# A change to a kernel

A Trainium2 kernel in raw Bass for eight cores. Each change is traced through the code before it is run; then its result is given, and at the end why.

## The inputs

The reference program's inputs, by name, type and shape, before any split over the cores:

~~~text
L0_attn_x: float32 [16, 256, 256]
L0_attn_Wq: float32 [256, 2048]
L0_attn_bq: float32 [2048]
L0_attn_Wk: float32 [256, 128]
L0_attn_bk: float32 [128]
L0_attn_Wv: float32 [256, 128]
L0_attn_bv: float32 [128]
L0_attn_Wo: float32 [2048, 256]
L0_attn_bo: float32 [256]
L0_ffn_SU_ug: float32 [256]
L0_ffn_SU_dp: float32 [1024]
L0_ffn_Wscale_ug: float32 [2048]
L0_ffn_Wscale_dp: float32 [256]
L0_ffn_W_up: float32 [1024, 256]
L0_ffn_W_gate: float32 [1024, 256]
L0_ffn_W_down: float32 [256, 1024]
L1_attn_Wqkv: float32 [256, 768]
L1_attn_Wo: float32 [256, 256]
L1_ffn_W_up: float32 [1024, 256]
L1_ffn_W_gate: float32 [1024, 256]
L1_ffn_W_down: float32 [256, 1024]
L2_attn_Wc: float32 [256, 64]
L2_attn_bc: float32 [64]
L2_attn_Wcq: float32 [64, 256]
L2_attn_bcq: float32 [256]
L2_attn_Wqr: float32 [64, 128]
L2_attn_bqr: float32 [128]
L2_attn_Wckv: float32 [256, 64]
L2_attn_bckv: float32 [64]
L2_attn_Wck: float32 [64, 256]
L2_attn_bck: float32 [256]
L2_attn_Wkr: float32 [256, 128]
L2_attn_bkr: float32 [128]
L2_attn_Wv: float32 [64, 256]
L2_attn_bv: float32 [256]
L2_attn_Wo: float32 [256, 256]
L2_attn_bo: float32 [256]
L2_ffn_w1: float32 [704, 256]
L2_ffn_w2: float32 [704, 256]
L2_ffn_w3: float32 [256, 704]
L3_attn_wq: float32 [256, 256]
L3_attn_wk: float32 [64, 256]
L3_attn_wv: float32 [64, 256]
L3_attn_wo: float32 [256, 256]
L3_ffn_lut: float32 [16]
L3_ffn_gate_idx: int32 [688, 256]
L3_ffn_up_idx: int32 [688, 256]
L3_ffn_down_idx: int32 [256, 688]
~~~

## The kernel

This version passes the check below. Parts that the changes do not touch are left out, as marked.

~~~python
from contextlib import ExitStack
from dataclasses import dataclass, field
from typing import Callable
import numpy as np
import concourse.bass as bass
import concourse.mybir as mybir
from concourse.alu_op_type import AluOpType as ALU
F32 = mybir.dt.float32
F32R = mybir.dt.float32r
BF16 = mybir.dt.bfloat16
I32 = mybir.dt.int32
U8 = mybir.dt.uint8
# ... lines 13 to 17 left out
TOK = 256
TILES = TOK // P
DIM = 256
DC = DIM // P
# ... lines 22 to 25 left out
def wait(eng, sem, per, b, k):
    if per * b + k > 0:
        eng.wait_ge(sem, per * b + k)
# ... lines 29 to 31 left out
class Memory:
# ... lines 33 to 38 left out
    def sem(self, name):
        if not self.sems:
            self.ctx.callback(self.clear_semaphores)
        self.sems.append(self.nc.alloc_semaphore(f"{self.name}_{name}"))
# ... lines 43 to 46 left out
class Region:
    def __init__(self, ap):
        self.ap, self.taken = ap, 0
    def take(self, *shape, dt=F32):
        size = int(np.prod(shape))
        view = self.ap[:, self.taken:self.taken + size]
        self.taken += size
        assert self.taken <= self.ap.shape[1], (self.taken, self.ap.shape)
        if dt is not F32:
            view = view.bitcast(dt)
        if len(shape) == 1:
            return view
        axes = "abcde"[:len(shape)]
        return view.rearrange(f"p ({' '.join(axes)}) -> p {' '.join(axes)}", **dict(zip(axes, shape)))
class Room:
    def __init__(self, nc, base, name, first, size):
        self.nc, self.base, self.name, self.at, self.end = nc, base, name, first, first + size
    def take(self, *shape, dt=F32, name=""):
        tensor = self.nc.alloc_sbuf_tensor_at(f"{self.name}{name}_{self.at}", [P, *shape], dt, offset=self.base + 4 * self.at)
        self.at += -(-int(np.prod(shape)) // 8) * 8
        assert self.at <= self.end, (self.name, name, self.at, self.end)
        return tensor[:]
@dataclass(eq=False)
class Stage:
    schedule: list
    sync: Callable
    tensor: Callable
    scalar: Callable
    vector: Callable
    gpsimd: Callable
    leaves: dict = field(default_factory=dict)
def nothing(eng):
# ... lines 79 to 81 left out
def bring(order, stage, steps, behind):
    taken = [(stage, step, k) for step, k in steps]
    for step in taken:
        order.remove(step)
    at = order.index(behind) + 1
    order[at:at] = taken
def perform(nc, stages, order):
# ... lines 89 to 92 left out
    with nc.Block() as block:
        @block.sync
        def _(sp):
            play({stage: stage.sync(sp) for stage in stages})
        @block.tensor
        def _(pe):
            play({stage: stage.tensor(pe) for stage in stages})
        @block.scalar
        def _(act):
            play({stage: stage.scalar(act) for stage in stages})
        @block.vector
        def _(dve):
            play({stage: stage.vector(dve) for stage in stages})
        @block.gpsimd
        def _(pool):
# ... lines 108 to 110 left out
def share(slot, slots, count):
    return range(slot * count // slots, (slot + 1) * count // slots)
# ... lines 113 to 127 left out
class SplitWeights(Preparation):
    def __init__(self, nc, m, name, pieces, plain=(), ring=2, after=None, raw=None, within=None, start=0):
        self.nc, self.pieces, self.plain, self.RING, self.after, self.within, self.start = nc, pieces, plain, ring, after, within, start
# ... lines 131 to 134 left out
        self.hi_done, self.lo_done = m.sem(f"{name}_hi_done"), m.sem(f"{name}_lo_done")
# ... lines 136 to 138 left out
    def load(self, sp, i):
        if i >= self.RING:
            sp.wait_ge(self.lo_done, i + 1 - self.RING)
        sp.dma_start(self.raw_of(i), self.pieces[i][0]).then_inc(self.loaded[i % self.RING], 16)
    def load_ahead(self, sp):
        for i in range(self.RING):
            self.load(sp, i)
    def load_plain(self, sp):
        for target, source in self.plain:
            sp.dma_start(target, source).then_inc(self.plain_loaded, 16)
    def round_hi(self, act, i):
        if i == 0 and self.after is not None:
            self.after(act)
        act.wait_ge(self.loaded[i % self.RING], 16 * (i // self.RING + 1))
        self.nc.scalar.copy(self.pieces[i][1], self.raw_of(i)).then_inc(self.hi_done, 1)
    def rest_lo(self, dve, i):
        dve.wait_ge(self.hi_done, i + 1)
        dve.tensor_tensor(self.pieces[i][2], self.raw_of(i), f32(self.pieces[i][1]), ALU.subtract).then_inc(self.lo_done, 1)
    def due(self, slot, slots):
        within = self.within or early(slots)
        return share(slot - self.start, within - self.start, len(self.pieces)) if self.start <= slot < within else ()
    def all_split(self, eng):
        eng.wait_ge(self.lo_done, len(self.pieces))
    def all_plain(self, eng):
        eng.wait_ge(self.plain_loaded, 16 * len(self.plain))
    def sync(self, sp, slot, slots):
        if slot == 0:
            if self.after is not None:
                self.after(sp)
            self.load_plain(sp)
        for i in self.due(slot, slots):
            self.load(sp, i)
    def scalar(self, act, slot, slots):
        for i in self.due(slot, slots):
            self.round_hi(act, i)
    def vector(self, dve, slot, slots):
        for i in self.due(slot, slots):
            self.rest_lo(dve, i)
        if slot == slots - 1:
            dve.wait_ge(self.lo_done, len(self.pieces))
class OpeningWeights(SplitWeights):
# ... lines 180 to 194 stand in the diff
        self.nc.scalar.copy(self.pieces[i][1], self.raw_of(i)).then_inc(self.hi_done, 1)
class AbsoluteSums(Preparation):
    RING = 3
    def __init__(self, m, name, matrices, raw, sums, after):
        self.halves, self.raw, self.sums, self.after = [], raw, sums, after
        for source in matrices:
            size = int(np.prod(source.shape[1:])) // 2
            self.halves += [flat(source)[:, 0:size], flat(source)[:, size:2 * size]]
        self.loaded = [m.sem(f"{name}_loaded{i}") for i in range(self.RING)]
        self.summed = m.sem(f"{name}_summed")
    def raw_of(self, k):
        return self.raw[:, k % self.RING, 0:self.halves[k].shape[1]]
    def all_summed(self, eng):
        eng.wait_ge(self.summed, len(self.halves))
    def load(self, sp):
        self.after(sp)
        for k, source in enumerate(self.halves):
            if k >= self.RING:
# ... lines 213 to 219 stand in the diff
class TernaryScales(Preparation):
    def __init__(self, m, name, counts, sums, sums_ready, scales, halves, total):
        self.counts, self.sums, self.sums_ready, self.scales, self.halves, self.total = counts, sums, sums_ready, scales, halves, total
        self.ones = m.sb(f"{name}_ones", [P, P])
        self.both = m.sb(f"{name}_both", [P, len(counts)])
        self.set_up, self.totalled, self.added = m.sem(f"{name}_set_up"), m.sem(f"{name}_totalled"), m.sem(f"{name}_added")
        self.scaled, self.halved = m.sem(f"{name}_scaled"), m.sem(f"{name}_halved")
    def tensor(self, pe, slot, slots):
        if slot == 1:
            self.sums_ready(pe)
            pe.wait_ge(self.set_up, 1)
            pe.matmul(self.total, self.ones[:], self.sums, start=True, stop=True).then_inc(self.totalled, 1)
    def vector(self, dve, slot, slots):
        if slot == 0:
            dve.memset(self.ones[:], 1.0).then_inc(self.set_up, 1)
        if slot == 2:
# ... lines 236 to 243 left out
            for sign, factor in enumerate((0.5, -0.5)):
                dve.tensor_scalar(self.halves[:, sign], self.scales, factor, None, ALU.mult).then_inc(self.halved, 1)
        if slot == slots - 1:
            dve.wait_ge(self.halved, 2)
class TernaryWeights(Preparation):
    RING = 2
    def __init__(self, m, name, matrices, raw, below, after):
        self.matrices, self.raw, self.below, self.after = matrices, raw, below, after
        self.loaded = [m.sem(f"{name}_loaded{i}") for i in range(self.RING)]
        self.compared, self.done = m.sem(f"{name}_compared"), m.sem(f"{name}_done")
        self.count = 2 * len(matrices)
# ... lines 255 to 266 left out
    def vector(self, dve, slot, slots):
        for i in share(slot, slots, self.count):
            _, ternary, half, minus_half = self.matrices[i // 2]
# ... lines 270 to 278 left out
        if slot == slots - 1:
            dve.wait_ge(self.done, self.count)
class LookedUpWeights:
# ... lines 282 to 296 left out
        self.lut, self.lut_loaded, self.chunks = lut, lut_loaded, chunks
# ... lines 298 to 312 left out
        self.count = 8 * (len(chunks) + 1) + 4
        self.until = 0
    def begin(self, fraction):
        at, self.until = self.until, round(fraction * self.count)
        return LookUpSpan(self, at, self.until)
    def leaf(self, c, v):
        return (self.x0[c % 2], self.y[0], self.xa, self.y[1], self.xb, self.y[0], self.xa, self.y[1])[v]
    def fold(self, act, c, k):
# ... lines 321 to 328 left out
        of = self.index if k == 0 else self.folded[k - 1]
        self.nc.scalar.activation(self.folded[k], of, ACT.Abs, bias=self.fold_bias[:, k:k + 1]).then_inc(self.fold_ready, 1)
    def write_leaf(self, act, c, v):
# ... lines 332 to 338 left out
        self.nc.scalar.activation(self.leaf(c, v), self.low_bit[:, c % 2], ACT.Identity, scale=self.steps[:, v:v + 1],
                                  bias=self.lut[:, 2 * v:2 * v + 1]).then_inc(self.leaf_ready, 1)
# ... lines 341 to 346 left out
    def merge(self, dve, c, k):
        x0, y = self.x0[c % 2], self.y
        to, of, bit = ((x0, y[0], 1), (self.xa, y[1], 1), (x0, self.xa, 2), (self.xb, y[0], 1), (self.xa, y[1], 1),
# ... lines 350 to 356 left out
        dve.copy_predicated(to, self.bit[:, c % 2, 3 - bit], of).then_inc(self.merged, 1)
# ... lines 358 to 363 left out
    def compare(self, pool, c, k):
# ... lines 365 to 372 left out
        of = self.index if k == 0 else self.folded[k - 1]
        to = self.low_bit[:, c % 2] if k == 3 else self.bit[:, c % 2, k]
        pool.tensor_scalar(to, of, self.THRESHOLDS[k], None, ALU.is_ge).then_inc(self.compared, 1)
    def load(self, pool, c):
        if c < len(self.chunks):
            if c > 0:
                pool.wait_ge(self.fold_ready, 3 * (c - 1) + 1)
                pool.wait_ge(self.compared, 4 * (c - 1) + 1)
            pool.dma_start(self.index, self.chunks[c][0]).then_inc(self.loaded, 16)
# ... lines 382 to 397 left out
    def wait_stored(self, eng, chunks):
        for parity, stored in enumerate(self.stored):
            eng.wait_ge(stored, 16 * len(range(parity, chunks, 2)))
class LookUpSpan(Preparation):
    def __init__(self, look_up, at, until):
        self.look_up, self.at, self.until = look_up, at, until
# ... lines 404 to 411 left out
class Beside:
    def __init__(self, *preparations):
        self.preparations = preparations
    def sync(self, sp, slot, slots):
        for p in self.preparations:
            p.sync(sp, slot, slots)
    def tensor(self, pe, slot, slots):
        for p in self.preparations:
            p.tensor(pe, slot, slots)
    def scalar(self, act, slot, slots):
        for p in self.preparations:
            p.scalar(act, slot, slots)
    def vector(self, dve, slot, slots):
        for p in self.preparations:
            p.vector(dve, slot, slots)
    def gpsimd(self, pool, slot, slots):
        for p in self.preparations:
            p.gpsimd(pool, slot, slots)
class Norm:
# ... lines 431 to 469 left out
    def wait_y(self, eng, n):
        eng.wait_ge(self.y_ready, TILES * (n + 1))
    def store(self, sp, n, target, stored):
        self.wait_y(sp, n)
        sp.dma_start(target, self.x_all[:, n % SEQS]).then_inc(stored, 16)
# ... lines 475 to 495 left out
def ffn_stage(nc, m_, i, turned, norm, bank, handed_over, hidden, w, act_func, act_scale=None, mul_scale=None, down_scale=None,
# ... lines 497 to 501 left out
    first = SEQS * i
# ... lines 503 to 539 left out
    def tensor(pe):
        def turn_x(b):
# ... lines 542 to 560 left out
        def down(n):
# ... lines 562 to 567 left out
            rows = slice(0, min(P, hidden - m * P))
# ... lines 569 to 627 left out
class FoldSources:
    FACTORS = ("signs_in", "signs_hidden", "act_scale", "mul_scale", "down_scale")
    def __init__(self, m, arrays, prefix, raw_region, factors, H):
# ... lines 631 to 640 left out
        self.loaded = {n: m.sem(f"{prefix}_{n}_loaded") for n in FFN_MATRICES + ("factors", "H")}
        self.transfers = [("factors", self.factors[:], arrays[f"{prefix}_factors"]), ("H", self.H[:], arrays["hadamard"])]
        self.transfers += [(n, self.raw[n], flat(arrays[f"{prefix}_{n}"])) for n in FFN_MATRICES]
    def load(self, sp):
        for n, target, source in self.transfers:
            sp.dma_start(target, source).then_inc(self.loaded[n], 16)
    def wait(self, eng, n):
        eng.wait_ge(self.loaded[n], 16)
def fold_stage(nc, m_, sources, w, ring, ring_free):
# ... lines 650 to 665 left out
    def cross(eng, target, source, n, distance):
        pairs = dict(two=2, r=distance * sources.shape[n][1])
        to, of = target.rearrange("p (g two r) -> p g two r", **pairs), source.rearrange("p (g two r) -> p g two r", **pairs)
        eng.tensor_tensor(to[:, :, 0], of[:, :, 0], of[:, :, 1], ALU.add).then_inc(paired, 1)
        eng.tensor_tensor(to[:, :, 1], of[:, :, 0], of[:, :, 1], ALU.subtract).then_inc(paired, 1)
    def tensor(pe):
        def fold(s):
            n, i, first, count = steps[s]
# ... lines 674 to 681 left out
            at = i * sources.shape[n][1] + first
            pe.matmul(ring[s % RING][:, 0:count], sources.H[:], crossed[n][:, at:at + count], start=True, stop=True).then_inc(folded, 1)
        return {"fold": fold}
    def scalar(act):
        def fold(s):
            n, i, first, count = steps[s]
# ... lines 688 to 693 left out
    def vector(dve):
# ... lines 695 to 709 left out
        def fold(s):
            n, i, first, count = steps[s]
# ... lines 712 to 740 left out
def heads_stage(nc, m_, i, turned_x, norm, bank, handed_over, consts, heads, kv_heads, dims, scale, w, split, rope, rooms, causal=False, beside=Beside()):
    SLOT = P // (4 if 3 * dims + 1 <= QUAD else 2)
    PER_BLOCK = P // SLOT
    BLOCKS, KV_BLOCKS = heads // PER_BLOCK, kv_heads // PER_BLOCK
    Q_COLS, K_COLS = heads * dims, kv_heads * dims
# ... lines 746 to 750 left out
    PER_SEQ = PAIRS // SEQS
    PER_GROUP = PER_BLOCK
# ... lines 753 to 763 left out
    def of_pair(p):
        s, at = divmod(p, PER_SEQ)
        first = 2 * at
# ... lines 767 to 777 left out
    for slot in range(PAIRS + LAG + 4):
        g, at = divmod(slot, PER_GROUP)
# ... lines 780 to 847 left out
    for step, k in schedule:
        if step == "turn":
            n = turn_count[k] - 1
            head = n < sum(len(turns_of(g)) for g in range(AHEAD))
            at = n % 3 if head else 0
# ... lines 853 to 865 left out
    def halves(bank):
# ... lines 867 to 873 left out
    def tensor(pe):
        def turn_x(s):
# ... lines 876 to 907 left out
        def turn(k):
# ... lines 909 to 921 left out
            for b in range(2):
                for t in range(TILES):
                    last = pe.transpose(bank[:, 2 * b + t], pad[:, s, t, (2 * i + b) * P:(2 * i + b + 1) * P], consts["ident"])
            last.then_inc(turned, 1)
        def add_masks(bank, mask):
            diagonal = bank.rearrange("p (b q) -> p b q", q=P)[:, 0:3:2]
            return pe.matmul(diagonal, consts["ident_bf16"], mask.unsqueeze(1).to_broadcast([P, 2, P]), start=False, stop=True,
                             skip_group_check=True)
        def scores(p):
            s, b, first = of_pair(p)
            kb = kv_block(b)
# ... lines 933 to 938 stand in the diff
                        pe.wait_ge(*handed_over[taken])
            if p >= 2:
                pe.wait_ge(max_ready, p - 1)
            for t, (at, start, end) in enumerate(spans):
                for j in range(2):
                    last = pe.matmul(pS[p % 2][:, j, at:at + end - start], qT[:, s, b, t * P:(t + 1) * P], alone(s, kb, first + j)[:, start:end],
                                     start=t == 0, stop=not causal, skip_group_check=True)
            if causal:
                for j in range(2):
                    last = add_masks(pS[p % 2][:, j], consts["mask_qk"])
            last.then_inc(scores_ready, 1)
        def scoresT(p):
# ... lines 951 to 963 left out
        def values(n):
            s, b, _ = of_pair(2 * n)
# ... lines 966 to 972 left out
            for t, (at, start, end) in enumerate(spans_T):
                for g in range(4):
                    kv = PER_BLOCK * kv_block((first + g) // PER_BLOCK) + (first + g) % PER_BLOCK
# ... lines 976 to 988 left out
        def turn_out(s):
# ... lines 990 to 1009 left out
    def scalar(act):
        def x_split(s):
            turned_x.to_hi(act, nc, first_n - SEQS + s, X_BANKS[s])
        def values_in(s):
# ... lines 1014 to 1016 left out
            nc.scalar.copy(v[:, s, :, :, 0:dims], halves(pV)[:, :, 0:K_COLS].rearrange("p t (h d) -> p t h d", d=dims)).then_inc(v_copied, 1)
# ... lines 1018 to 1039 left out
        def exponentials(p):
# ... lines 1041 to 1160 left out
def token_stage(nc, m_, i, turned_x, norm, bank, handed_over, consts, heads, nope, rope, scale, w, split, kept, shared, big, beside=Beside()):
# ... lines 1162 to 1164 left out
    Q_COLS, R_COLS = heads * nope, 2 * heads * rope
    LATENT = P // 2
    HALF_R = rope // 2
# ... lines 1168 to 1191 left out
    sums = m_.sb("sums", [P, 2, heads])
# ... lines 1193 to 1207 left out
    def sync(sp):
        def prepare(n):
# ... lines 1210 to 1212 left out
    def tensor(pe):
        def take(n):
            if n in handed_over:
                pe.wait_ge(*handed_over[n])
        def turn_x(s):
# ... lines 1218 to 1258 left out
        def scores(n):
# ... lines 1260 to 1272 left out
            pe.matmul(bank, consts["ident"], some[:, n % 2], start=False, stop=False, skip_group_check=True).then_inc(some_used, 1)
# ... lines 1274 to 1303 left out
    def scalar(act):
# ... lines 1305 to 1317 left out
        def exponentials(n):
# ... lines 1319 to 1326 left out
    def vector(dve):
# ... lines 1328 to 1335 left out
        def rotate(n):
# ... lines 1337 to 1340 left out
            halves = pA[:, Q_COLS:2 * TOK].rearrange("p (h two d) -> p h two d", two=2, d=HALF_R)
# ... lines 1342 to 1370 left out
        def weigh(n):
            dve.wait_ge(probs_ready, n + 1)
            dve.tensor_reduce(sums[:, n % 2], probs[:, n % 2], AX.X, ALU.add).then_inc(summed, 1)
            dve.wait_ge(summed, n + 1)
            dve.reciprocal(inv_sum[:, n % 2], sums[:, n % 2]).then_inc(inverted, 1)
# ... lines 1376 to 1397 left out
        def prepare(n):
# ... lines 1399 to 1402 left out
    def gpsimd(pool):
# ... lines 1404 to 1441 left out
        def prepare(n):
# ... lines 1443 to 1448 left out
QUARTET = 4
V_COLS = 130
WIDE_PROBS = 4
class Sequence:
# ... lines 1453 to 1455 left out
    def ordinal(self, key, b):
# ... lines 1457 to 1459 left out
        if isinstance(body, int):
            before = sum(len(present(at)) for at in range(-1, body))
            return before + present(body).index(key) + 1
        before = len(present(-1)) + len(present(0)) + (body - 1) * len(self.keys)
        return before + [k for k, _ in self.keys].index(key) + 1
def wide_stage(nc, m_, i, norm, bank, consts, x_loaded, heads, scale, w, bias, split, rooms, beside=Beside(), load_ahead=()):
    WD = P
    QUARTETS = heads // QUARTET
    schedule = []
    for g in range(QUARTETS):
        for j in range(QUARTET):
            h = QUARTET * g + j
            schedule.append(("scores", h + QUARTET))
            schedule.append(("scoresT", h))
            schedule.append(("values", h - 1))
            if h == 0:
# ... lines 1476 to 1482 stand in the diff
                schedule.append(("turn_out", h - 3))
            if (h - 4) % 2 == 1:
                schedule.append(("out", h - 4))
            if j == QUARTET - 1:
                schedule.append(("turn_max", h + 1))
            if h == 7:
                schedule.append(("normalise", -heads))
# ... lines 1490 to 1504 stand in the diff
    for b in range(-1, SEQS + 2):
        for at, (step, h) in enumerate(schedule):
            if at % EVERY == 0:
                whole.append(("prepare", (b + 1) * PER_BODY + at // EVERY))
            if exists(b + h // heads):
                whole.append((step, (b + h // heads, h % heads)))
    bank_q = Sequence([((step, h % heads), -(h // heads)) for step, h in schedule if step in ("q", "k", "v")])
    bank_t = Sequence([((step, h % heads), -(h // heads)) for step, h in schedule
                       if step in ("turn_x", "turn_max", "turn_out")])
# ... lines 1514 to 1524 left out
    def halves(n):
# ... lines 1526 to 1544 left out
    def tensor(pe):
        def turn_x(k):
# ... lines 1547 to 1564 left out
        def q_(k):
# ... lines 1566 to 1568 left out
            pe.wait_ge(split.lo_done, Q_PIECE + h // QUARTET + 1)
            project(bank_q_of(("q", h), b)[:, 0], w["q"][:, :, :, h * WD:(h + 1) * WD], b, par).then_inc(projected, 1)
        def k_(k):
            b, h = k
            par = b % 2
            pe.wait_ge(emptied_t, bank_t.ordinal(("turn_x", 0), b))
            bank_q_free(("k", 0), b)
            pe.wait_ge(split.lo_done, K_PIECE + 1)
            project(bank_q_of(("k", 0), b)[:, 0], w["k"], b, par).then_inc(projected, 1)
        def v_(k):
# ... lines 1579 to 1581 left out
            pe.wait_ge(split.lo_done, V_PIECE + 1)
# ... lines 1583 to 1595 left out
                last = pe.matmul(pS[:, t], qT[:, HI, h, t * P:(t + 1) * P], kT[:, par, HI], start=t == 0, stop=True,
                                 skip_group_check=True)
            last.then_inc(scores_ready, 1)
        def scoresT(k):
            b, h = k
# ... lines 1601 to 1607 stand in the diff
                              start=t == 0 and kp == qp == HI, stop=False, skip_group_check=True)
            if h % QUARTET == 0:
                pe.wait_ge(emptied_t, bank_t.ordinal(("turn_max", h), b))
            for t in range(TILES):
                last = pe.matmul(pST[h % 2][:, t], consts["pick_row"][:, h % QUARTET], max_row[:, h // QUARTET % 2],
# ... lines 1613 to 1626 left out
        def turn_out(k):
# ... lines 1628 to 1635 left out
        def out(k):
            b, h = k
            par = b % 2
            pe.wait_ge(emptied_t, bank_t.ordinal(("turn_out", h), b))
            pe.wait_ge(split.lo_done, OUT_PIECE + h // QUARTET + 1)
# ... lines 1641 to 1650 left out
        def turn_max(k):
            b, h = k
            par = b % 2
            pe.wait_ge(max_ready, heads * b + h + QUARTET)
# ... lines 1655 to 1658 left out
        def start(_):
            pe.wait_ge(set_up, 2)
            consts["loaded"](pe)
        return {"start": start, "turn_x": turn_x, "k": k_, "v": v_, "q": q_, "scores": scores, "scoresT": scoresT, "values": values,
                "turn_out": turn_out, "out": out, "turn_max": turn_max}
    def scalar(act):
        def turned_x_hi(k):
            b, h = k
            par = b % 2
            act.wait_ge(turned, bank_t.ordinal(("turn_x", 0), b))
            nc.scalar.copy(xT[:, par, HI].rearrange("p c q -> p (c q)"), pT.rearrange("p a b -> p (a b)")).then_inc(turned_hi, 1)
        def turned_out_hi(k):
            b, h = k
            par = b % 2
            act.wait_ge(turned, bank_t.ordinal(("turn_out", h), b))
# ... lines 1674 to 1676 left out
        def k_hi(k):
            b, h = k
            par = b % 2
            if b == 0:
                act.wait_ge(split.plain_loaded, 16 * len(split.plain))
            act.wait_ge(projected, bank_q.ordinal(("k", 0), b))
            nc.scalar.activation(kT[:, par, HI], bank_q_of(("k", 0), b)[:, 0], ACT.Identity, bias=bias["k"]).then_inc(projected_hi, 1)
        def q_hi(k):
# ... lines 1685 to 1687 left out
            wait(act, scoresT_ready, heads, b, h + 1 - heads)
            nc.scalar.activation(qT[:, HI, h], bank_q_of(("q", h), b)[:, 0], ACT.Identity, bias=bias["q"][:, h:h + 1]).then_inc(projected_hi, 1)
        def exponentials(k):
            b, h = k
            par = b % 2
# ... lines 1693 to 1707 stand in the diff
            par = b % 2
            dve.wait_ge(turned_hi, hi_t.ordinal(("turn_x", 0), b))
            dve.tensor_tensor(xT[:, par, LO], pT.rearrange("p (c t) q -> p c (t q)", c=DC), f32(xT[:, par, HI]),
                              ALU.subtract).then_inc(emptied_t, 1)
        def turned_out_lo(k):
            b, h = k
            par = b % 2
            dve.wait_ge(turned_hi, hi_t.ordinal(("turn_out", h), b))
            dve.tensor_tensor(oT[:, LO, h // 2 % 2], pT.rearrange("p (n t) q -> p n (t q)", n=2),
                              f32(oT[:, HI, h // 2 % 2]), ALU.subtract).then_inc(emptied_t, 1)
        def turned_max(k):
# ... lines 1719 to 1721 left out
            wait(dve, scoresT_ready, heads, b, h + QUARTET - 2 * QUARTET)
            dve.tensor_copy(max_row[:, h // QUARTET % 2], pT[:, 0:2].rearrange("p a b -> p (a b)")).then_inc(emptied_t, 1)
        def k_lo(k):
            b, h = k
            par = b % 2
            if b == 0:
                dve.wait_ge(split.plain_loaded, 16 * len(split.plain))
# ... lines 1729 to 1744 left out
        def maxima(k):
# ... lines 1746 to 1752 left out
            dve.tensor_reduce(neg_max[:, :, h % QUARTET], pS, AX.X, ALU.max, negate=True).then_inc(max_ready, 1)
# ... lines 1754 to 1773 left out
            norm.add_and_measure(dve, first_n + b, pOut, norm.x_all[:, b])
        def normalise(k):
            norm.normalise(dve, first_n + k[0])
        def start(_):
            dve.memset(v[:], 0.0).then_inc(v_cleared, 1)
# ... lines 1779 to 1786 stand in the diff
                beside.vector(dve, slot - PER_BODY, BESIDES)
            for i in split_at(slot):
                split.rest_lo(dve, i)
        return {"start": start, "prepare": prepare, "turn_x": turned_x_lo, "turn_out": turned_out_lo, "turn_max": turned_max, "k": k_lo, "q": q_lo,
                "v": v_biased, "scores": maxima, "values": divide, "out": measure, "normalise": normalise}
    def gpsimd(pool):
        def add_bias(k):
            b, h = k
            par = b % 2
            if h == 1:
                pool.wait_ge(turned, bank_t.ordinal(("turn_x", 0), b))
# ... lines 1798 to 1802 left out
        def start(_):
            consts["filled"](pool)
            pool.wait_ge(split.plain_loaded, 16 * len(split.plain))
        def prepare(slot):
# ... lines 1807 to 1817 left out
def into_heads(order, ffn, count, heads):
    bring(order, heads, [("set_pads", 0), ("turn_x", 0)], (ffn, "down", count - 4))
    bring(order, heads, [("x_split", 0)], (ffn, "down", count - 3))
    bring(order, heads, [("sides", 0)], (ffn, "down", count - 2))
    bring(order, heads, [("sides", 1), ("v", 0)], (ffn, "measure", 1))
def from_heads(order, heads, ffn, turning, splitting, opening):
    bring(order, ffn, [("turn_x", 0)], (heads, *turning))
    bring(order, ffn, [("x_split", 0)], (ffn, "turn_x", 0) if turning == splitting else (heads, *splitting))
    bring(order, ffn, [("hidden", 0), ("beside", 0)], (heads, *opening))
    bring(order, ffn, [("hidden", 1), ("halves", 0), ("beside", 1)], (heads, "turn_out", 1))
    bring(order, ffn, [("hidden", 2), ("halves", 1), ("down", 0), ("beside", 2)], (heads, "out", 1))
LUT_DONE = {"a0": 0.35, "f0": 0.5, "a1": 0.85, "f1": 1.0}
def place_constants(m):
    return {"ident": m.sb("ident", [P, P])[:], "minus_half": m.sb("minus_half", [P, TILES])[:], "eps": m.sb("eps", [P, TILES])[:],
            "ident_bf16": m.sb("ident_bf16", [P, P], BF16)[:], "mask_qk": m.sb("mask_qk", [P, P], BF16)[:],
            "mask_kq": m.sb("mask_kq", [P, P], BF16)[:], "pick_row": m.sb("pick_row", [P, QUARTET, P], F32R)[:],
            "lut": m.sb("lut", [P, 16])[:]}
# ... lines 1835 to 1847 stand in the diff
                load_x(sp, s)
            sp.dma_start(c["lut"], arrays["f3_lut"]).then_inc(lut_loaded, 16)
            sp.dma_start(masks, arrays["masks"]).then_inc(masks_loaded, 16)
        return {"load": load}
    def scalar(act):
# ... lines 1853 to 1875 stand in the diff
    def x_to(b):
        return output[b].rearrange("(t p) d -> p t d", p=P)
    def pieces_of(prefix, w):
        pieces = []
        for n, ap in w.items():
            for first in range(0, ap.shape[3], TOK) if n == "sides" else (0,):
                columns = slice(first, min(first + TOK, ap.shape[3])) if n == "sides" else slice(0, ap.shape[3])
                pieces.append((arrays[f"{prefix}_{n}"][:, :, columns], ap[:, HI, :, columns], ap[:, LO, :, columns]))
        return pieces
    def carve(region, prefix, names, parts):
        return {n: region.take(*([parts] if parts else []), *arrays[f"{prefix}_{n}"].shape[1:], dt=F32R if parts else F32, name=f"{prefix}_{n}") for n in names}
    def plain_of(prefix, kept):
        return [(ap, arrays[f"{prefix}_{n}"]) for n, ap in kept.items()]
    with ExitStack() as ctx:
# ... lines 1890 to 1892 left out
        consts = place_constants(m)
        lut_loaded = m.sem("entries_loaded")
        x_loaded = [m.sem(f"x_loaded{s}") for s in range(SEQS)]
        lut = LookedUpWeights(m, "lut", consts["lut"], lut_loaded, [
# ... lines 1897 to 1902 left out
        halves = m.sb("halves", [P, 2, 6])
# ... lines 1904 to 1908 left out
        def bank(n, count=1):
            return psum[:, n] if count == 1 else psum[:, n:n + count]
        def room(first, size, name=""):
            return Room(nc, base, name, first, size)
        def finished(stage):
            return lambda eng: norm.wait_y(eng, SEQS * stage + SEQS - 1)
# ... lines 1915 to 1919 left out
        def heads_rooms(prefix, places, by_sin):
            return {n: room(at, size, f"{prefix}_{n}") for n, (at, size) in places.items()} | {"by_sin": by_sin}
        def kept_of(prefix, names):
            return carve(room(KEPT, 832), prefix, names, 0)
        with ExitStack() as own:
            mem = Memory(nc, own, "a0", room(A0_REST, MASKS - A0_REST, "a0_"))
            heads = 16
            raw_room = room(A0_RAW, A0_REST - A0_RAW, "a0_")
            w = {"k": raw_room.take(2, DC, P, dt=F32R), "v": raw_room.take(2, DC, TOK, dt=F32R),
                 "q": room(A0_Q, 8192, "a0_q").take(2, DC, heads * P, dt=F32R), "out": room(A0_OUT, 8192, "a0_out").take(2, heads, DIM, dt=F32R)}
            biases = mem.sb("biases", list(arrays["a0_biases"].shape))
            ends = np.cumsum([1, heads, P, DIM])
            bias = {n: biases[:, int(end - size):int(end)] for n, end, size in zip(("k", "q", "v", "out"), ends, (1, heads, P, DIM))}
            opening = Region(shared)
            kv = opening.take(DC * P + DC * TOK)
# ... lines 1935 to 1966 stand in the diff
            fold, f0_folded = fold_stage(nc, fold_mem, f0_sources, f0_w, [bank(4), bank(5)], ring_free)
            prep = Memory(nc, own, "prep", room(SMALL + 32, 136, "f0_"))
            a1 = carve(room(OF_ATTENTION, 4096), "a1", ("sides", "v", "out"), 2)
            a1_kept = kept_of("a1", ("rope",))
            a1_split = SplitWeights(nc, prep, "a1_split", pieces_of("a1", a1), plain_of("a1", a1_kept), after=finished(0), raw=room(LOW, 1024, "a1_raw").take(2, 512), start=3)
            counts = [FFN_HIDDEN[layer] * DIM for layer, _ in ternary_matrices]
            to_scales = TernaryScales(prep, "ternary", counts, absolute_sums[:], sums.all_summed, scales[:], halves, bank(5)[:, 0:2 * len(ternary_matrices)])
            f0_mem = Memory(nc, own, "f0", room(OF_HIDDEN, HIGH - OF_HIDDEN, "f0_"))
            f0 = ffn_stage(nc, f0_mem, 1, turned, norm, bank, a0.leaves | {4: f0_folded, 5: f0_folded}, FFN_HIDDEN[0], f0_w, ACT.Silu,
                           f0_sources.factor["act_scale"], f0_sources.factor["mul_scale"],
                           beside=Beside(a1_split, to_scales, lut.begin(LUT_DONE["f0"])), hidden_ready=f0_folded)
            own_shared = Region(shared)
            a1_mem = Memory(nc, own, "a1", None)
            f1_w, f1_ternary = ternary(a1_mem, 1, 0, own_shared.take(2, 1024), own_shared.take(2, 512).bitcast(BF16), lambda eng: norm.wait_y(eng, SEQS))
            a1_rooms = heads_rooms("a1", {"qT": (0, 4096), "kT": (4096, 4096), "q_pad": (LOW, 4096), "k_pad": (HIGH, 4096), "rotated": (18432, 1024),
                                    "inv_sum": (SMALL, 32), "probs": (20480, 3072), "stackedO": (16384, 1024), "o": (17408, 1024)}, own_shared)
            a1 = heads_stage(nc, a1_mem, 2, turned, norm, bank, f0.leaves, consts, 16, 16, 16, 1 / float(np.sqrt(16)), a1, a1_split, a1_kept["rope"],
                             a1_rooms, causal=True, beside=Beside(f1_ternary, lut.begin(LUT_DONE["a1"])))
            a2 = carve(room(OF_ATTENTION, 4096), "a2", ("latent", "tok", "kr", "out"), 2)
            a2_kept = kept_of("a2", ("rope", "tok_bias", "latent_bias", "out_bias"))
            a2_split = SplitWeights(nc, m, "a2_split", pieces_of("a2", a2), plain_of("a2", a2_kept), after=finished(2),
                                    raw=room(HIGH, 2048, "a2_raw").take(2, 1024), start=4)
            f1_mem = Memory(nc, own, "f1", room(OF_HIDDEN, HIGH - OF_HIDDEN, "f1_"))
            f1 = ffn_stage(nc, f1_mem, 3, turned, norm, bank, a1.leaves, FFN_HIDDEN[1], f1_w, ACT.Silu, *(scales[:, k:k + 1] for k in range(3)),
                           beside=Beside(a2_split, lut.begin(LUT_DONE["f1"])), hidden_ready=(f1_ternary.done, f1_ternary.count))
            order = in_order(start, a0, fold, f0, a1, f1)
            for what, behind in (("down1", 1), ("down2", 3), ("down4", 5), ("act", 7)):
                bring(order, fold, [("cross", what)], (a0, "values", (1, behind)))
            bring(order, fold, [("scale", "factors"), ("scale", "down")], (a0, "values", (1, 0)))
            for n in range(8):
# ... lines 1997 to 2003 stand in the diff
            bring(order, f0, [("hidden", 1), ("halves", 0), ("beside", 1)], (a0, "out", (1, 15)))
            into_heads(order, f0, 16, a1)
            from_heads(order, a1, f1, ("values", 7), ("values", 7), ("divide", 3))
            perform(nc, (start, a0, fold, f0, a1, f1), order)
        with ExitStack() as own:
            heads, nope, rope = 16, 16, 8
            a2_mem = Memory(nc, own, "a2", room(LOW, 8192, "a2_"))
            f2_w, f2_ternary = ternary(a2_mem, 2, 3, lut.buffers[:, 2:6].rearrange("p (r a) b -> p r (a b)", r=2),
                                       lut.buffers[:, 6:8].bitcast(BF16), lambda eng: lut.wait_stored(eng, len(lut.chunks)))
            a2 = token_stage(nc, a2_mem, 4, turned, norm, bank, {}, consts, heads, nope, rope, 1 / float(np.sqrt(nope + rope)), a2, a2_split, a2_kept,
                             Region(shared), room(0, 8192, "a2_big"), beside=Beside(f2_ternary))
# ... lines 2015 to 2066 left out
def layout(i):
# ... lines 2068 to 2084 left out
    halves = (np.arange(dims) % (dims // 2), np.arange(dims) < dims // 2)
    order = (np.arange(DIM // dims)[:, None] * dims + np.concatenate([np.arange(0, dims, 2), np.arange(1, dims, 2)])).ravel()
# ... lines 2087 to 2104 left out
    halves = (np.arange(rope_dims) % half, np.arange(rope_dims) < half)
# ... lines 2106 to 2108 left out
    slot = np.arange(32)
    head = 4 * (4 * (slot // 16) + slot % 4) + slot // 4 % 4
    order = (head[:, None] * rope_dims + np.arange(rope_dims)).ravel()
# ... lines 2112 to 2120 left out
def kernel(**inputs):
    import concourse.bacc as bacc
    from concourse.bass_utils import run_bass_kernel_spmd
    arrays = layout({n: np.asarray(v) for n, v in inputs.items()})
# ... lines 2125 to 2134 left out
~~~

## The check

Each version is built for the chip and then run in the instruction-level simulator with its race detector on. The run must end, and the outputs must be finite and agree with the reference within bounds. A version can fail by a data race, a semaphore race, a deadlock, NaN or inf, wrong values, a read of memory that it has not written, or a refusal by the build. The simulator fills memory that was never written with NaN and refuses most reads of bytes that still belong to an earlier tile.

## Change 1, to the kernel above

~~~diff
--- before.py
+++ after.py
@@ -180,15 +180,13 @@
     def __init__(self, nc, m, name, pieces, raws, transfers, biases):
         self.nc, self.pieces, self.raws, self.transfers, self.plain, self.after = nc, pieces, raws, transfers, [biases], None
         self.loaded = [m.sem(f"{name}_loaded{n}") for n in range(len(transfers))]
-        self.transfer_of = {piece: n for n, (_, _, of, _) in enumerate(transfers) for piece in of}
+        self.transfer_of = {piece: n for n, (_, _, of) in enumerate(transfers) for piece in of}
         self.plain_loaded = m.sem(f"{name}_plain_loaded")
         self.hi_done, self.lo_done = m.sem(f"{name}_hi_done"), m.sem(f"{name}_lo_done")
     def raw_of(self, i):
         return self.raws[i]
     def load(self, eng, n):
-        target, source, _, halved = self.transfers[n]
-        if halved:
-            eng.wait_ge(self.lo_done, halved)
+        target, source, _ = self.transfers[n]
         eng.dma_start(target, source).then_inc(self.loaded[n], 16)
     def round_hi(self, act, i):
         act.wait_ge(self.loaded[self.transfer_of[i]], 16)
@@ -213,7 +211,8 @@
                 sp.wait_ge(self.summed, k + 1 - self.RING)
             sp.dma_start(self.raw_of(k), source).then_inc(self.loaded[k % self.RING], 16)
     def vector(self, dve, slot, slots):
-        for k in share(slot - slots // 16, slots // 2, len(self.halves)) if slots // 16 <= slot < slots // 16 + slots // 2 else ():
+        first, within = 5, 18
+        for k in share(slot - first, within, len(self.halves)) if first <= slot < first + within else ():
             dve.wait_ge(self.loaded[k % self.RING], 16 * (k // self.RING + 1))
             dve.tensor_reduce(self.sums[:, k:k + 1], self.raw_of(k), AX.X, ALU.add,
                               apply_absolute_value=True).then_inc(self.summed, 1)
@@ -933,6 +932,8 @@
             if p % PER_GROUP == 0:
                 pe.wait_ge(turn_copied, turn_count["q", s, b // 2])
                 pe.wait_ge(k_copied, K_TURNS * s + kb // 2 + 1)
+            if p == 0 and causal:
+                consts["cast"](pe, 4)
             if p < 2:
                 for taken in (2 * p, 2 * p + 1):
                     if taken in handed_over:
@@ -1476,7 +1477,7 @@
                 schedule.append(("turn_x", heads))
             if h == 1:
                 schedule.append(("k", heads))
-            if h == 3:
+            if h == 11:
                 schedule.append(("v", heads))
             schedule.append(("q", h + 2 * QUARTET))
             if (h - 3) % 2 == 1:
@@ -1490,15 +1491,10 @@
     EVERY = 4
     PER_BODY = -(-len(schedule) // EVERY)
     BESIDES = SEQS * PER_BODY
-    K_PIECE, V_PIECE, Q_PIECE, OUT_PIECE, AT_ONCE = 0, 1, 2, 2 + QUARTETS, 1
-    OUT_SLOT = 16
+    K_PIECE, V_PIECE, Q_PIECE, OUT_PIECE = 0, 1, 2, 2 + QUARTETS
+    SPLIT_SLOTS = (1, 2, 4, 13, 17, 20, 22, 23, 25, 26)
     def split_at(slot):
-        if slot >= OUT_SLOT:
-            slot, first = slot - OUT_SLOT, OUT_PIECE
-        else:
-            slot, first = slot - 2, AT_ONCE
-        end = OUT_PIECE if first < OUT_PIECE else len(split.pieces)
-        return [piece for piece in range(first, end) if slot == 2 * (piece - first)]
+        return [piece for piece, at in enumerate(SPLIT_SLOTS) if at == slot]
     def exists(b):
         return 0 <= b < SEQS
     whole = [("start", None)]
@@ -1601,7 +1597,7 @@
             par = b % 2
             wait(pe, probs_ready, heads, b, h - 1)
             if (b, h) == (0, 0):
-                consts["cast"](pe)
+                consts["cast"](pe, 1)
             for t in range(TILES):
                 for kp, qp in ((HI, HI), (HI, LO), (LO, HI)):
                     pe.matmul(pST[h % 2][:, t], kT[:, par, kp, t * P:(t + 1) * P], qT[:, qp, h],
@@ -1693,15 +1689,12 @@
             act.wait_ge(scoresT_ready, heads * b + h + 1)
             wait(act, values_done, heads, b, h + 1 - WIDE_PROBS)
             nc.scalar.activation(probs[:, h % WIDE_PROBS], pST[h % 2], ACT.Exp, scale=scale).then_inc(probs_ready, 1)
-        def start(_):
-            for i in range(AT_ONCE):
-                split.round_hi(act, i)
         def prepare(slot):
             if 0 <= slot - PER_BODY < BESIDES:
                 beside.scalar(act, slot - PER_BODY, BESIDES)
             for i in split_at(slot):
                 split.round_hi(act, i)
-        return {"start": start, "prepare": prepare, "turn_x": turned_x_hi, "turn_out": turned_out_hi, "k": k_hi, "q": q_hi, "scoresT": exponentials}
+        return {"prepare": prepare, "turn_x": turned_x_hi, "turn_out": turned_out_hi, "k": k_hi, "q": q_hi, "scoresT": exponentials}
     def vector(dve):
         def turned_x_lo(k):
             b, h = k
@@ -1779,8 +1772,6 @@
             dve.memset(neg_max[:], 0.0).then_inc(set_up, 1)
             dve.wait_ge(v_cleared, 1)
             dve.memset(v[:, :, :, WD:WD + 1], 1.0).then_inc(set_up, 1)
-            for i in range(AT_ONCE):
-                split.rest_lo(dve, i)
             dve.wait_ge(set_up, 2)
         def prepare(slot):
             if 0 <= slot - PER_BODY < BESIDES:
@@ -1835,13 +1826,14 @@
 def constants_stage(m, c, arrays, x_all, x_loaded, lut_loaded, masks, split):
     ident_loaded, masks_loaded, filled, cast = m.sem("ident_loaded"), m.sem("masks_loaded"), m.sem("filled"), m.sem("cast")
     c["loaded"] = lambda eng: eng.wait_ge(ident_loaded, 16)
-    c["cast"] = lambda eng: eng.wait_ge(cast, 4)
+    c["cast"] = lambda eng, count: eng.wait_ge(cast, count)
     c["filled"] = lambda eng: eng.wait_ge(filled, 2)
     def load_x(eng, s):
         eng.dma_start(x_all[:, s], arrays["x"][s]).then_inc(x_loaded[s], 16)
     def sync(sp):
         def load(_):
             sp.dma_start(c["ident"], arrays["ident"]).then_inc(ident_loaded, 16)
+            split.load_plain(sp)
             for n in range(1, 5):
                 split.load(sp, n)
             for s in range(1, SEQS):
@@ -1853,23 +1845,23 @@
         def load(_):
             load_x(act, 0)
             split.load(act, 0)
-            split.load_plain(act)
         return {"load": load}
     def vector(dve):
         def cast_all(_):
             dve.wait_ge(ident_loaded, 16)
             dve.tensor_copy(c["pick_row"], c["ident"][:, 0:QUARTET].unsqueeze(2).to_broadcast([P, QUARTET, P])).then_inc(cast, 1)
+        def cast_masks(_):
             dve.tensor_copy(c["ident_bf16"], c["ident"]).then_inc(cast, 1)
             dve.wait_ge(masks_loaded, 16)
             for i, n in enumerate(("mask_qk", "mask_kq")):
                 dve.tensor_copy(c[n], masks[:, i]).then_inc(cast, 1)
-        return {"cast": cast_all}
+        return {"cast": cast_all, "masks": cast_masks}
     def gpsimd(pool):
         def fill(_):
             pool.memset(c["minus_half"], -0.5).then_inc(filled, 1)
             pool.memset(c["eps"], LN_EPS).then_inc(filled, 1)
         return {"load": fill}
-    return Stage([("load", 0), ("cast", 0)], sync, nothing, scalar, vector, gpsimd)
+    return Stage([("load", 0), ("cast", 0), ("masks", 0)], sync, nothing, scalar, vector, gpsimd)
 A0_Q, A0_OUT, A0_QT, A0_RAW, A0_REST, MASKS = 0, 8192, 16384, 24576, 29184, 37056
 OF_ATTENTION, LOW, SMALL, KEPT, OF_HIDDEN, HIGH, OF_FFN = 8192, 12288, 19456, 23552, 24384, 26944, 31040
 def build(nc, arrays, output, looked_up):
@@ -1935,32 +1927,33 @@
             k_end = DC * P
             split_pieces = [(None, w["k"][:, HI], w["k"][:, LO]), (None, w["v"][:, HI], w["v"][:, LO])]
             raws = [kv[:, 0:k_end].rearrange("p (a b) -> p a b", a=DC), kv[:, k_end:].rearrange("p (a b) -> p a b", a=DC)]
-            transfers = [(kv, arrays["a0_kv"], (0, 1), 0)]
+            transfers = [(kv, arrays["a0_kv"], (0, 1))]
             for g in range(heads // QUARTET):
                 columns = slice(g * QUARTET * P, (g + 1) * QUARTET * P)
                 split_pieces.append((None, w["q"][:, HI, :, columns], w["q"][:, LO, :, columns]))
                 raws.append(opening.take(DC, QUARTET * P))
-                transfers.append((raws[-1], arrays["a0_q"][:, g], (2 + g,), 0))
+                transfers.append((raws[-1], arrays["a0_q"][:, g], (2 + g,)))
             of_out = raw_room.take(3, QUARTET * DIM)
+            out_homes = [opening.take(QUARTET * DIM)] + [of_out[:, n] for n in range(3)]
             for g in range(heads // QUARTET):
                 rows = slice(g * QUARTET, (g + 1) * QUARTET)
                 split_pieces.append((None, w["out"][:, HI, rows], w["out"][:, LO, rows]))
-                raws.append(of_out[:, g % 3].rearrange("p (a b) -> p a b", b=DIM))
-                transfers.append((raws[-1], arrays["a0_out"][:, rows], (6 + g,), 7 if g == 3 else 0))
+                raws.append(out_homes[g].rearrange("p (a b) -> p a b", b=DIM))
+                transfers.append((raws[-1], arrays["a0_out"][:, rows], (6 + g,)))
             split = OpeningWeights(nc, mem, "split", split_pieces, raws, transfers, (biases, arrays["a0_biases"]))
             sums = AbsoluteSums(mem, "sums", [arrays[f"f{layer}_{n}"] for layer, n in ternary_matrices], of_out, absolute_sums[:], split.all_split)
             def load_out(sp):
-                for n in range(5, 8):
+                for n in range(5, 9):
                     split.load(sp, n)
             def load_fold(sp):
-                sp.wait_ge(split.lo_done, 6)
+                sp.wait_ge(split.lo_done, 7)
                 f0_sources.load(sp)
             f0_sources = FoldSources(mem, arrays, "f0", shared, f0_factors, f0_H)
             rooms = {"xT": turned.xT, "qT": room(A0_QT, 8192, "a0_qT").take(2, heads, TOK, dt=F32R), "oT": mem.sb("oT", [P, 2, 2, 2, TOK], F32R)}
             masks = room(MASKS, 2 * P, "masks").take(2, P)
             start = constants_stage(mem, consts, arrays, x_all, x_loaded, lut_loaded, masks, split)
             a0, ring_free = wide_stage(nc, mem, 0, norm, bank, consts, x_loaded, heads, float(1 / np.sqrt(np.float32(P))), w, bias, split, rooms,
-                                       beside=Beside(lut.begin(LUT_DONE["a0"]), sums), load_ahead=(load_out, load_fold, lambda sp: split.load(sp, 8), sums.load))
+                                       beside=Beside(lut.begin(LUT_DONE["a0"]), sums), load_ahead=(load_out, load_fold, sums.load))
             of_f0 = room(A0_Q, 8192)
             f0_w = carve(of_f0, "f0", ("act", "mul"), 2) | {"down": rooms["qT"][:, :, 0:FFN_HIDDEN[0] // P]}
             fold_mem = Memory(nc, own, "fold", room(A0_RAW, 4096, "fold_"))
@@ -1997,7 +1990,7 @@
                 bring(order, fold, [("fold", 2 * n)], (a0, "scoresT", (1, 8 + n)))
                 bring(order, fold, [("fold", 2 * n + 1)], (a0, "values", (1, 7 + n)))
             bring(order, fold, [("cross", "mul")], (fold, "fold", 7))
-            bring(order, start, [("cast", 0)], (a0, "q", (0, 3)))
+            bring(order, start, [("masks", 0)], (a0, "q", (0, 11)))
             bring(order, f0, [("turn_x", 0)], (a0, "values", (1, 15)))
             bring(order, f0, [("x_split", 0)], (a0, "out", (1, 13)))
             bring(order, f0, [("hidden", 0), ("beside", 0)], (a0, "turn_out", (1, 15)))
~~~

### Trace

1. The hunks, in order.
   - `OpeningWeights`: the `halved` field and its wait on `lo_done` go; transfers become triples.
   - `AbsoluteSums.vector`: the window becomes 18 slots from slot 5.
   - Heads `scores`: PE waits `cast` >= 4 at p == 0 when causal.
   - Wide schedule: `v` moves from h == 3 to h == 11.
   - `SPLIT_SLOTS` replaces `AT_ONCE` and `OUT_SLOT`.
   - Wide `scoresT`: the wait on `cast` drops from 4 to 1.
   - ACT `start` and the DVE early split go.
   - Constants: biases load on SP; the cast is divided into `cast` and `masks`.
   - Build: out piece 0 gets a home in `opening`; `load_out` covers 5 to 8; `load_fold` waits for 7; `masks` is brought behind q (0,11).

2. Transfer indices. Transfer 0 is kv for pieces (0, 1), 1 to 4 are q for pieces 2 to 5, and 5 to 8 are out for pieces 6 to 9. The comprehension `for n, (_, _, of)` matches triples, and `load` unpacks three. ACT loads 0, SP loads 1 to 4, and `range(5, 9)` loads the rest, so each `loaded[n]` gets one 16 and is waited at 16. The piece count stays 10, so `all_split` waits for 10.

3. Homes. `raw_room` has 29184 - 24576 = 4608 words: k 2·2·128 = 512, v 2·2·256 = 1024, `of_out` 3·1024 = 3072, total 4608, all as before. Out piece 0 sits in `opening` behind 768 + 4·1024 = 4864 words, ending at 5888. The width of `shared` is in left-out lines. The same `shared` is handed to `FoldSources` as its raw region. `f0_w` with act and mul fits 8192 words at hidden 1024, and `into_heads(order, f0, 16, a1)` agrees with that hidden size (2 sequences of 8 blocks). Three such plain matrices are 3·2048 = 6144 words, above 5888. The sum cannot be formed exactly, but nothing printed contradicts the fit.

4. Does removing the `halved` wait expose an overwrite? Formerly out piece 3 reused `of_out[:, 0]`. Now `out_homes` gives four distinct ranges, so transfer 8 writes fresh bytes. The first reuse of `of_out` is `sums.load`, which begins with `self.after(sp)`, a wait for `lo_done` 10. Each `rest_lo` waits for `hi_done`, so ACT's reads are covered too.

5. Does `f0_sources.load` overwrite out piece 0 in `shared`? `sp.wait_ge(split.lo_done, 7)` covers pieces 0 to 6. DVE is the only incrementer and takes them in ascending order. The old 6 would have been short; 7 is exact. Its load, transfer 5, is issued by `load_out`, earlier in the tuple, so SP does not block on its own later work.

6. Slot positions. The schedule holds 16·4 + 3 + 8 + 8 + 4 + 1 = 88 steps, so `PER_BODY` is 22 and slot s precedes index 4s. In body -1, h=0 fills indices 0 to 5 and h=1 has k at 9. Slot 1 precedes index 4 and slot 2 precedes 8, so pieces 0 and 1 are split before k. q (0,0) comes at h=8, index 48, needs `lo_done` 3, and piece 2 is at slot 4. q (0,4) is at h=12, index 70, needs 4, and piece 3 is at slot 13 (index 52). q (0,8) is the index 4 step of body 0, which is slot 23's range; piece 4 is at slot 17. q (0,12) at index 26 has piece 5 at slot 20. The first out, (0,1), is at h=5, index 32 of body 0, slot 30; piece 6 is at slot 22. The last out pieces come at 23, 25 and 26. Every split precedes its consumer in all engines' common order, so no cycle arises.

7. Sums. Beside slot 5 is absolute slot 27, after piece 9 at 26, so DVE does not wait for a load that itself waits for DVE. The ternary matrices seem to be 6, giving 12 halves. `share(17, 18, 12)` is range(11, 12), at beside slot 22, absolute 44, the first slot of body 1. Fold memory overlies `of_out`, and its first brought step follows values (1,0), index 8 of that body. The old window ended at beside slot 23, so the new one ends earlier, and DVE issues all sums before any fold step.

8. Moving `v`. In body -1 it is index 63, between q (0,2) and q (0,3). `bank_q` is a `Sequence` built from `schedule`, so ordinals follow the move. v (0) precedes values (0,0), which sits at h=1 of body 0. v (1) is at body 0, h=11; values (0,15) still comes in body 1, and that overlap existed with h == 3 as well. Does the later v (1) reading `w["v"]` meet fold writes at A0_RAW? They start in body 1, after DVE has consumed v (1)'s bank. The last two bank_q users, q (1,14) and q (1,15), are unchanged, and the total count too, so the banks handed to the fold ring keep their parity.

9. Casts. DVE increments `cast` by `pick_row` first, then `ident_bf16`, then two masks. The Trainium skill describes VectorE's queue as strict FIFO, so value 1 is `pick_row`, which is what wide `scoresT` reads. `ident_bf16` and the masks are read in `add_masks`; a1's scores wait for 4 at p == 0, before its first causal matmul, and later causal work is behind it on PE. The semaphore lives in `own`, the same context as a1, so it is not cleared between. `cast_masks` needs `masks_loaded`, issued by SP in `start`, free of any dependence. q (0,11) exists at body 0, h=3, so `bring` finds it.

10. Removed ACT `start`: `cast` likewise had only a vector entry, so absent keys are already tolerated. `load_plain` on SP still gives 16 to `plain_loaded`, and `k_hi`, `k_lo` and the gpsimd start wait for it. DVE `start` retains its `set_up` waits.

11. Weighing. The riskiest new access is out piece 0 in `shared`, which the fold sources later overwrite; the wait for `lo_done` 7 closes it. The remaining uncertainty is the width of `shared` and the left-out fold waits. The forecast is a pass.

Verdict before the run: it passes the check (chance of passing: 82 in 100).

### Result

The version passed the check.

## Why change 1 passed

A near version failed with a data race:

~~~text
RaceCondition: Single-core race (core 0)
WRITE(fold_one_24576_67) without proper synchronization with prior op WRITE(a0__26112_54) that updates a0_sums_loaded0 to 64, but this WRITE only waited on a0_sums_loaded0 >= 48. The prior op is SDMA packets on HWDGE queue of SP (qSPDynamicHW) engines 0,1,2,3,4,5,6,7,8,9,10,11,12,13,14,15 (#27 on engine 0).
Prior Instruction I-142 :  SP DMACopy wait:S[a0_sums_summed]>=7 out=[dt.float32@a0__26112_54_set:[[3072, 128], [1, 768]]] in=[dt.float32@in_f2_mul_set+768:[[1536, 128], [1, 768]]] queue=qSPDynamicHW mode=Copy oob_is_err=True cce_op=AluOpType.bypass single_packet=False ant_dge_precooked=True  update:S[a0_sums_loaded0]+=16
[cut]
~~~

From that version to this one:

~~~diff
--- before.py
+++ after.py
@@ -212,6 +212,6 @@
             sp.dma_start(self.raw_of(k), source).then_inc(self.loaded[k % self.RING], 16)
     def vector(self, dve, slot, slots):
-        first = slots // 5
-        for k in share(slot - first, slots // 2, len(self.halves)) if first <= slot < first + slots // 2 else ():
+        first, within = 5, 18
+        for k in share(slot - first, within, len(self.halves)) if first <= slot < first + within else ():
             dve.wait_ge(self.loaded[k % self.RING], 16 * (k // self.RING + 1))
             dve.tensor_reduce(self.sums[:, k:k + 1], self.raw_of(k), AX.X, ALU.add,
@@ -1493,5 +1493,5 @@
     BESIDES = SEQS * PER_BODY
     K_PIECE, V_PIECE, Q_PIECE, OUT_PIECE = 0, 1, 2, 2 + QUARTETS
-    SPLIT_SLOTS = (1, 2, 4, 13, 17, 21, 23, 25, 27, 29)
+    SPLIT_SLOTS = (1, 2, 4, 13, 17, 20, 22, 23, 25, 26)
     def split_at(slot):
         return [piece for piece, at in enumerate(SPLIT_SLOTS) if at == slot]
~~~

The easiest place to break is the reuse of `of_out`: `AbsoluteSums` streams matrix halves through it, and the fold stage then writes its own tensors over the same words. The deciding rule, from the code and the message, is that DVE must be synchronized with every load of a ring slot, here by its own waits on `loaded`, before it overwrites that slot.

`BESIDES` is 44. The near version had `first = slots // 5`, which is 8, and a window of 22 slots. Half k=9, whose load waits for `summed` >= 7 and brings `loaded0` to 64, was then consumed at beside slot 26, which is index 16 of body 1. `("scale", "down")` follows values (1,0) at index 8, so `fold_one_24576` was written when only 48 (k=6) had been waited for, as the message reports. The message as printed does not name the writing engine; DVE is the one that waits on these semaphores. The message shows those two values and the ring word 26112.

Now `first, within = 5, 18` puts k=9 at beside slot 19 and the last half, k=11, at slot 22, which is index 0 of body 1. The first fold step stands behind values (1,0) at index 8. DVE has therefore waited for 64 on all three ring semaphores and issued every sum.

The new `SPLIT_SLOTS` makes this start possible. Its last piece is at absolute slot 26, and the window opens at 27. The load itself waits for ten pieces.

On a chip. No chip run of this version is shown, and a pass in the simulator leaves that open.

The trace in hindsight. The forecast was right. Step 7 decided it: last sum at beside slot 22, first fold step at index 8 of body 1, pieces complete before the first sum. Its 12 halves were hedged ("seem to be 6"); the message supports them, since the second half of `f2_mul` is k=9. Step 3 rested on left-out lines for the width of `shared`, and step 8 on unseen bank waits; the pass settles both for the simulator. Step 7 argued by issue order of the sums and did not spell out that the waits for `loaded` also order the DMA writes, which is what the near version's message is about.

To carry over. When work placed by a slot window is moved in a kernel that reuses its buffer, compute the slot of the last item and compare it with the first step that overwrites the buffer. Compare the first item likewise with the last step its loads wait for.
